# A change to a kernel

A Trainium2 kernel in raw Bass for eight cores. Each change is traced through the code before it is run; then its result is given, and at the end why.

## The inputs

From the reference program:

~~~python
kernel_name = 'mk_prb_d1_jaxref_1024_4d715f'
def setup_inputs(seed: int = 0):
    np.random.seed(seed)
    _w = jnp.asarray
    def _L0_attn_setup():
        import jax, jax.numpy as jnp
        import numpy as np
        NUM_HEADS = 16
        EPS = 1e-05
        key = jax.random.key(seed)
        ks = jax.random.split(key, 9)
        B, S, D = (2, 2048, 1024)
        s = 1.0 / np.sqrt(D)
        return {'x': jax.random.normal(ks[0], (B, S, D), dtype=jnp.float32), 'Wq': jax.random.uniform(ks[1], (D, D), jnp.float32, -s, s), 'bq': jax.random.uniform(ks[2], (D,), jnp.float32, -s, s), 'Wk': jax.random.uniform(ks[3], (D, D), jnp.float32, -s, s), 'bk': jax.random.uniform(ks[4], (D,), jnp.float32, -s, s), 'Wv': jax.random.uniform(ks[5], (D, D), jnp.float32, -s, s), 'bv': jax.random.uniform(ks[6], (D,), jnp.float32, -s, s), 'Wo': jax.random.uniform(ks[7], (D, D), jnp.float32, -s, s), 'bo': jax.random.uniform(ks[8], (D,), jnp.float32, -s, s)}
    _L0_attn_in = _L0_attn_setup()
    def _L0_ffn_setup():
        import jax, jax.numpy as jnp
        import numpy as np
        LN_EPS = 1e-12
        key = jax.random.key(seed)
        ks = jax.random.split(key, 8)
        B, S, H, I, E = (4, 2048, 1024, 4096, 8)
        sH = 1.0 / np.sqrt(H)
        sI = 1.0 / np.sqrt(I)
        return {'hidden_states': jax.random.normal(ks[0], (B, S, H), dtype=jnp.float32), 'Wr': jax.random.uniform(ks[1], (E, H), jnp.float32, -sH, sH), 'W1': jax.random.uniform(ks[2], (E, H, I), jnp.float32, -sH, sH), 'b1': jax.random.uniform(ks[3], (E, I), jnp.float32, -sH, sH), 'Wo': jax.random.uniform(ks[4], (I, H), jnp.float32, -sI, sI), 'bo': jax.random.uniform(ks[5], (H,), jnp.float32, -sI, sI), 'gamma': jnp.ones((H,), jnp.float32), 'beta': jnp.zeros((H,), jnp.float32)}
    _L0_ffn_in = _L0_ffn_setup()
    _d = {
        "L0_attn_x": _L0_attn_in["x"],
        "L0_attn_Wq": _L0_attn_in["Wq"],
        "L0_attn_bq": _L0_attn_in["bq"],
        "L0_attn_Wk": _L0_attn_in["Wk"],
        "L0_attn_bk": _L0_attn_in["bk"],
        "L0_attn_Wv": _L0_attn_in["Wv"],
        "L0_attn_bv": _L0_attn_in["bv"],
        "L0_attn_Wo": _L0_attn_in["Wo"],
        "L0_attn_bo": _L0_attn_in["bo"],
        "L0_ffn_Wr": _L0_ffn_in["Wr"],
        "L0_ffn_W1": _L0_ffn_in["W1"],
        "L0_ffn_b1": _L0_ffn_in["b1"],
        "L0_ffn_Wo": _L0_ffn_in["Wo"],
        "L0_ffn_bo": _L0_ffn_in["bo"],
        "L0_ffn_gamma": _L0_ffn_in["gamma"],
        "L0_ffn_beta": _L0_ffn_in["beta"],
    }
    _x0 = _d["L0_attn_x"]
    _d["L0_attn_x"] = jax.random.normal(jax.random.fold_in(jax.random.key(seed), 1), (4, 4096, 1024), dtype=_x0.dtype)
    del _x0
    return _d
~~~

## The kernel

This version passes the check below. Parts that the changes do not touch are left out, as marked.

~~~python
import numpy as np
import ml_dtypes
from contextlib import ExitStack
import concourse.bass as bass
import concourse.mybir as mybir
from concourse.bass_utils import run_bass_kernel_spmd
F32 = mybir.dt.float32
BF16 = mybir.dt.bfloat16
I32 = mybir.dt.int32
AF = mybir.ActivationFunctionType
ALU = mybir.AluOpType
AX = mybir.AxisListType.X
# ... lines 13 to 17 left out
NP = 8
CAPS = [296, 288, 284, 272, 264, 260, 256, 256]
BASE = [sum(CAPS[:r]) for r in range(NE + 1)]
NSLOT = BASE[NE]
NBLK = NSLOT // 128
NPASS = 8
XA = [(0, 296, 584)[r % 3] for r in range(NE)]
XR = 868
HR = 768
EPS1 = 1e-5
EPS3 = 1e-12
def groups_first():
    out = []
    for k in range(3):
        out.append([("Q", k), ("K", k), ("K", 4 + k), ("V", k), ("NQ", k), ("NK", k),
                    ("V", 4 + k), ("NK", 4 + k)])
# ... lines 34 to 39 stand in the diff
    out += [("NK", i) for i in range(4, 8)] + [("V", 6), ("V", 7)]
    if g == 1:
        out.append(("RT", 0))
    return out
def n_units(kind):
    return 8 if kind in ("Q", "K", "V") else 1
def base_of(g):
    return 32 * g + (1 if g >= 2 else 0)
def index_of(g):
    seq = [x for blk in groups_first() for x in blk] if g == 0 else groups_fill(g)
    return {key: base_of(g) + i for i, key in enumerate(seq)}
# ... lines 51 to 57 stand in the diff
    for i in range(0, len(seq), 2):
        two = tuple(seq[i:i + 2])
        kind = two[0][0]
        for part in range(n_parts(kind)):
            for phase in range(2):
                runs += [(two, part, phase, u) for u in range(n_steps(kind))]
        runs.append(None)
    def spread(rate):
        plan, at, credit = [[] for _ in range(128)], 0, 0.0
        for n in range(124):
            credit = min(credit + rate, 3.0)
            if at < len(runs) and runs[at] is None:
                at += 1
                continue
            while at < len(runs) and runs[at] and credit >= 1 and len(plan[n]) < 2:
                if plan[n] and plan[n][-1][:3] != runs[at][:3]:
                    break
                plan[n].append(runs[at])
                at += 1
                credit -= 1
        return plan, at >= len(runs) - 1
    rate = 1.0
    while not spread(rate)[1]:
        rate += 0.01
    return spread(rate)[0]
def build():
    nc = bass.Bass("TRN2", target_bir_lowering=False)
    x_h = nc.dram_tensor("xseq", [S, D], F32, kind="ExternalInput").ap()
    wq_h = nc.dram_tensor("wq_c", [NP, 128, 1024], F32, kind="ExternalInput").ap()
    wk_h = nc.dram_tensor("wk_c", [NP, 128, 1024], F32, kind="ExternalInput").ap()
# ... lines 88 to 121 left out
    with ctx:
# ... lines 123 to 125 left out
        constf = sb(ctx, "constf", 161, F32)
# ... lines 127 to 133 left out
        four = constf[:, 145:153]
# ... lines 135 to 142 left out
        bn = [part(12) for j in range(2)]
# ... lines 144 to 151 left out
        bnx = part(12)
# ... lines 153 to 159 left out
        mk = part(1)
        msw = part(1)
        msi = sb(ctx, "msi", 1, I32)
# ... lines 163 to 168 stand in the diff
        idxg = sb(ctx, "idxg", NBLK, I32)
        idxs = sb(ctx, "idxs", NBLK, I32)
        st_x = ExitStack()
# ... lines 172 to 175 left out
        O_u = sb(st_a, "O_u", 16 * 1024, BF16)
        wo = sb(st_a, "wo", 8 * 1024, BF16)
# ... lines 178 to 239 left out
        V = [None, None]
        KT[0] = sb(st_b, "KT0", S, BF16)
        QT[0] = sb(st_b, "QT0", T, BF16)
        V[0] = sb(st_b, "V0", 32 * 192, BF16)
# ... lines 244 to 248 left out
        V[1] = sb(st_c, "V1", 32 * 192, BF16)
# ... lines 250 to 253 left out
        xnb = [sb(st_c, f"xnb{j}", D, BF16) for j in range(2)]
        xt = [sb(st_c, f"xt{j}", D, F32) for j in range(6)]
        st_c.close()
# ... lines 257 to 266 stand in the diff
        hT = sb(st_b, "hT", 32 * HR, BF16)
        bo2s = sb(st_b, "bo2s", D, F32)
        w1r += [sb(st_b, f"w1r{j}", 2048, BF16) for j in range(4, 8)]
# ... lines 270 to 277 left out
        fb = [ps(pa, f"fb{j}", 512, F32) for j in range(2)]
# ... lines 279 to 289 left out
        def sem(name):
            return E(nc.semaphore(name))
# ... lines 292 to 294 left out
        s_bos = sem("s_bos")
# ... lines 296 to 312 left out
        s_F = sem("s_F")
        s_E = sem("s_E")
# ... lines 315 to 318 left out
        s_P = sem("s_P")
# ... lines 320 to 323 left out
        s_O = sem("s_O")
# ... lines 325 to 333 left out
        s_wo = sem("s_wo")
# ... lines 335 to 337 left out
        s_op = sem("s_op")
        s_ob = sem("s_ob")
        s_rl = sem("s_rl")
        s_os = sem("s_os")
# ... lines 342 to 347 stand in the diff
        f_lp = sem("f_lp")
        f_ix = sem("f_ix")
        f_g = [sem(f"f_g{j}") for j in range(3)]
# ... lines 351 to 366 left out
        f_all = [f_li, f_lp, f_ix, *f_g, f_T, f_X, *f_w, f_Z, f_G, f_Y, f_Ye, f_x, f_xa, f_be, *f_rb, *f_xg,
                 f_vs, f_sq, f_o, *f_sc]
# ... lines 369 to 380 stand in the diff
                    out_se[f] = n_se
                else:
# ... lines 383 to 389 stand in the diff
                    if (part, phase, u) == (n_parts(two[0][0]) - 1, 1, n_steps(two[0][0]) - 1):
                        at.setdefault(n, []).extend(two)
            done_at.append(at)
# ... lines 393 to 410 left out
        def pe_times():
            at, now = {("T", b): 0.0 for b in range(3)}, 0.0
            for e in range(NE):
                outs = [(b, oc) for b in blocks_of_step(e) for oc in range(32)]
                for ic in range(32):
                    now += CAPS[e] / 300
                    at["Z", e * 32 + ic] = now
                    if ic % 8 == 4 and ic // 8 >= 1 and ic // 8 - 1 < len(loads_of_step(e)):
# ... lines 419 to 428 left out
        def pool_order():
# ... lines 430 to 437 left out
            return [what for _, what in sorted(todo, key=lambda x: x[0])]
# ... lines 439 to 444 left out
        def _(sy):
            for i in range(32):
                row = (i // 2) * 128 + (T if i % 2 else 0)
                if i >= 6:
                    sy.wait_ge(s_np if i % 2 else s_nm, i // 2 - 2)
                sy.dma_start(out=xt[i % 6][:, :], in_=x_h[row:row + 128, :]).then_inc(s_xl[i % 6], 16)
            sy.wait_ge(s_to, 16)
            sy.dma_start(out=iota, in_=iota_c[:, :]).then_inc(s_io, 16)
            sy.wait_ge(s_F, n_groups)
            sy.dma_start(out=bos[:, :], in_=bo_h[:, :]).then_inc(s_bos, 16)
            sy.wait_ge(s_wo2c, 16 * 16)
            for c in range(16):
# ... lines 457 to 469 stand in the diff
            if b >= 3:
                ge.wait_ge(f_T, b - 2)
# ... lines 472 to 496 left out
                out=w1r[k % 8][:, :], out_offset=None, in_=w1bf[:, :],
                in_offset=bass.IndirectOffsetOnAxis(widx[:, k:k + 1], 0)).then_inc(f_w[k % 8], 16)
# ... lines 499 to 506 stand in the diff
                    gp_gather_xe(ge, i)
                elif what == "X":
                    gp_gather_x(ge, i)
                elif what == "SC":
# ... lines 511 to 514 left out
        def _(ge):
# ... lines 516 to 520 left out
            ge.memset(V[0][:, :].rearrange("p (c s) -> p c s", s=192)[:, :, 64:128], 1.0).then_inc(s_ms, 1)
# ... lines 522 to 525 left out
            for t in range(16):
# ... lines 527 to 530 left out
                ge.tensor_scalar(out=xnb[j][:, :], in0=xt[(2 * t + 1) % 6][:, :], scalar1=rsp[j][:, 1:2],
                                 scalar2=nmp[j][:, 1:2], op0=ALU.mult, op1=ALU.add).then_inc(s_np, 1)
# ... lines 533 to 535 left out
            ge.wait_ge(s_np, 16)
            ge.memset(V[1][:, :].rearrange("p (c s) -> p c s", s=192)[:, :, 64:128], 1.0).then_inc(s_ms, 1)
            def cast_w1(k):
# ... lines 539 to 556 stand in the diff
                        ge.dma_start(out=wo[:, lo:lo + 2048], in_=wo_h[:, lo:lo + 2048]).then_inc(s_wo, 16)
            ge.wait_ge(s_ix, 1)
            for r in range(NE):
# ... lines 560 to 565 stand in the diff
                ge.wait_ge(s_xns[j], 16 * 8)
            ge.wait_ge(s_O, 32)
            for j in range(4):
# ... lines 569 to 578 stand in the diff
            with ge.If(n > 1):
                with ge.Fori(1, n) as _p:
                    for j in range(3):
# ... lines 582 to 591 left out
                    ge.wait_ge(f_ix, 1)
# ... lines 593 to 607 left out
        def te_hidden(te, e, ic):
            z = e * 32 + ic
            k = z // 2
            if ic == 0:
                te.wait_ge(f_X, -(-BASE[e + 1] // 128))
            if ic % 2 == 0:
# ... lines 614 to 616 left out
            for kc in range(8):
                lo = kc * XR + XA[e]
                ins = te.matmul(zp[z % 2][:, 0:CAPS[e]],
                                w1r[k % 8][:, kc * 256 + (ic % 2) * 128:kc * 256 + (ic % 2 + 1) * 128],
                                xeT[:, lo:lo + CAPS[e]],
                                start=(kc == 0), stop=(kc == 7))
            ins.then_inc(f_Z, 1)
        def te_out(te, b, ic):
            if ic == 0:
# ... lines 626 to 628 left out
            lo = ic * HR + (b * 128) % HR
            for hb in range(2):
                ins = te.matmul(yp[b % 2][:, hb * 512:(hb + 1) * 512], hT[:, lo:lo + 128],
                                wo2[:, ic * 1024 + hb * 512:ic * 1024 + (hb + 1) * 512],
                                start=(ic == 0), stop=(ic == 31))
            if ic == 31:
                ins.then_inc(f_Y, 1)
# ... lines 636 to 642 stand in the diff
                    te_hidden(te, e, ic)
                    if ic % 8 == 4 and ic // 8 >= 1 and ic // 8 - 1 < len(ins_b):
                        te_block_in(te, ins_b[ic // 8 - 1])
                    for b, oc in outs[ic * len(outs) // 32:(ic + 1) * len(outs) // 32]:
# ... lines 647 to 652 left out
            for hb in range(2):
                for ic in range(32):
                    lo = ic * HR + (b * 128) % HR
                    ins = te.matmul(yp[b % 2][:, hb * 512:(hb + 1) * 512], hT[:, lo:lo + 128],
                                    wo2[:, ic * 1024 + hb * 512:ic * 1024 + (hb + 1) * 512],
                                    start=(ic == 0), stop=(ic == 31))
                ins.then_inc(f_Y, 1)
        @block.tensor
        def _(te):
            def unit(key, u):
                kind, i = key
                f = idx[0][key]
                bank = fb[f % 2]
                w = wqkv[0]
                if u == 0 and f >= 2:
                    if f - 2 in out_ve:
                        te.wait_ge(s_E, out_ve[f - 2])
                    else:
                        te.wait_ge(s_E0, out_se[f - 2])
                if kind in ("Q", "K"):
                    off = 0 if kind == "Q" else 1024
                    ins = te.matmul(bank[:, :], w[:, off + u * 128:off + (u + 1) * 128],
                                    xnT[:, u * S + i * 512:u * S + (i + 1) * 512],
                                    start=(u == 0), stop=(u == 7))
                elif kind == "V":
                    j = u // 2
                    for kc in range((u % 2) * 4, (u % 2) * 4 + 4):
                        tok = (4 * i + j) * 128
                        ins = te.matmul(bank[:, j * 128:(j + 1) * 128],
# ... lines 682 to 684 left out
                else:
                    te.wait_ge(s_sqr, squares_upto(0, key))
                    sl = square_slot(0, key)
                    ins = te.matmul(bank[:, :], bones[:, :], sqq[:, sl * 512:(sl + 1) * 512],
                                    start=True, stop=True)
                if u == n_units(kind) - 1:
                    ins.then_inc(s_F, 1)
            halves = [0]
            def step(g, two, part, phase, u):
                kind = two[0][0]
                last = u == n_steps(kind) - 1
                w = wqkv[g % 2]
                if u == 0:
                    if phase == 0 and part == 0:
                        te.wait_ge(s_E, out_ve[idx[g][two[0]] - 1])
                        if kind in ("NQ", "NK"):
# ... lines 701 to 706 stand in the diff
                    for b, (_, i) in enumerate(two):
                        r0 = 64 * ((b + phase + part) % 2)
                        r1 = r0 + 64
                        if kind in ("Q", "K"):
                            off = (0 if kind == "Q" else 1024) + u * 128
                            ins = te.matmul(fb[b][:, :], w[r0:r1, off:off + 128],
                                            xnT[r0:r1, u * S + i * 512:u * S + (i + 1) * 512],
                                            start=(phase == 0 and u == 0), stop=(phase == 1 and last))
                        elif kind == "V":
                            tok = (4 * i + part) * 128
                            ins = te.matmul(fb[b][:, part * 128:(part + 1) * 128],
# ... lines 718 to 723 stand in the diff
                                            start=(phase == 0), stop=(phase == 1))
                        else:
                            sl = square_slot(g, (kind, i))
                            ins = te.matmul(fb[b][:, :], bones[r0:r1, :], sqq[r0:r1, sl * 512:(sl + 1) * 512],
                                            start=(phase == 0), stop=(phase == 1))
                        if last and phase == 1 and part == n_parts(kind) - 1 and (kind != "V" or k == 7):
                            ins.then_inc(s_F, 1)
                if last and phase == 0:
# ... lines 732 to 734 left out
            first = groups_first()
# ... lines 736 to 792 left out
            def copied(f):
                if f > seen[0]:
                    if f in out_ve:
                        te.wait_ge(s_E, out_ve[f])
# ... lines 797 to 799 left out
            def scores(n):
                g, r = divmod(n, 128)
                qt, c = divmod(r, 32)
                copied(idx[g][("Q", qt)])
                copied(idx[g][("K", c // 4)])
                if n >= 2:
                    te.wait_ge(s_P, n - 1)
# ... lines 807 to 812 left out
            def values(n, rows, h, x):
                c = n % 32
                lo = rows * 64
                first = rows == 0 if h == x else rows == 1
                return te.matmul(acc[h][:, :],
                                 V[(n // 128) % 2][lo:lo + 64, c * 192 + h * 64:c * 192 + h * 64 + 128],
                                 P[n % 6][lo:lo + 64, h * 512:(h + 1) * 512],
                                 start=(c == 0 and first), stop=(c == 31 and not first))
# ... lines 821 to 827 stand in the diff
                                        oneR[h * 64:h * 64 + 64, tt * 128:(tt + 1) * 128],
                                        oneB[h * 64:h * 64 + 64, tt * 3 * NBLK:(tt + 1) * 3 * NBLK],
                                        start=(tt == 0), stop=(tt == 15))
                if k == 3:
                    ins.then_inc(s_lp, 1)
# ... lines 833 to 836 left out
            for key in first[3][6:]:
                project(key)
            for p in range(513):
                n = 2 * p
# ... lines 841 to 847 stand in the diff
                if n + 2 < 1024:
                    te.wait_ge(s_P, n + 1)
                    scores(n + 2)
                if fresh:
                    for two, part, phase, u in plan[0]:
                        step(g + 1, two, part, phase, u)
                    te.wait_ge(s_P, n + 2)
                    scores(n + 3)
                    for two, part, phase, u in plan[1]:
                        step(g + 1, two, part, phase, u)
                    te.wait_ge(s_cp, a // 32)
                if a >= 0:
                    te.wait_ge(s_P, a + 2)
                    copied(idx[a // 128][("V", (a % 32) // 4)])
# ... lines 862 to 867 left out
                if not fresh:
                    for two, part, phase, u in plan[0]:
                        step(g + 1, two, part, phase, u)
                    if n + 3 < 1024:
                        te.wait_ge(s_P, n + 2)
# ... lines 873 to 877 left out
                    values(a + 1, 0, 1 - x, x)
                    values(a + 1, 1, x, x).then_inc(s_V, 1)
# ... lines 880 to 894 stand in the diff
                    for hb in range(2):
                        ins = te.matmul(yp[tt % 2][:, hb * 512:(hb + 1) * 512],
                                        O_u[:, tt * 1024 + g * 128:tt * 1024 + (g + 1) * 128],
                                        wo[:, g * 1024 + hb * 512:g * 1024 + (hb + 1) * 512],
                                        start=(g == 0), stop=(g == 7))
                ins.then_inc(s_op, 1)
# ... lines 901 to 917 left out
        def se_block_in(se, b):
# ... lines 919 to 922 left out
            lo = XA[e] + 128 * b - BASE[e]
# ... lines 924 to 926 left out
            se.activation(out=view[:, :, lo:lo + n], in_=src[:, :, 0:n], func=AF.Copy).then_inc(f_X, 1)
        def se_gelu(se, e, ic):
            z = e * 32 + ic
            se.wait_ge(f_Z, z + 1)
            lo, cap = BASE[e] % HR, CAPS[e]
            n = min(cap, HR - lo)
            bias = b1s[:, e * 32 + ic:e * 32 + ic + 1]
            if n < cap:
                se.activation(out=hT[:, ic * HR:ic * HR + cap - n], in_=zp[z % 2][:, n:cap],
                              func=AF.Gelu, bias=bias)
            se.activation(out=hT[:, ic * HR + lo:ic * HR + lo + n], in_=zp[z % 2][:, 0:n],
                          func=AF.Gelu, bias=bias).then_inc(f_G, 1)
        def se_ffn(se, first):
            for e in range(NE):
                ins_b = loads_of_step(e)
# ... lines 942 to 951 stand in the diff
            for k in range(3):
                j = (NBLK - 3 + k) % 2
# ... lines 954 to 957 left out
        def _(se):
            for dst, src in [(constf, cf_c), (constb, cb_c)]:
# ... lines 960 to 963 left out
            first = groups_first()
            def project(key):
                kind, i = key
                if kind not in ("Q", "K"):
                    return
                f = idx[0][key]
                dst, bias = (QT[0], bqs[:, 0:1]) if kind == "Q" else (KT[0], bks[:, 0:1])
                slot = 0 if kind == "Q" else 1 if i < 4 else 2
                se.wait_ge(s_F, f + 1)
                if i % 4 >= 1:
                    se.wait_ge(s_F, idx[0][{0: ("NQ", i - 1), 1: ("NK", i - 1), 2: ("NK", i - 1)}[slot]] + 1)
                se.activation(out=sqq[:, slot * 512:(slot + 1) * 512], in_=fb[f % 2][:, :],
                              func=AF.Square, bias=bias).then_inc(s_sqr, 1)
                se.activation(out=dst[:, i * 512:(i + 1) * 512], in_=fb[f % 2][:, :],
                              func=AF.Identity, bias=bias).then_inc(s_E0, 1)
            for i in range(20):
# ... lines 980 to 987 left out
                if i >= 8:
                    k, j = divmod(i - 8, 4)
                    for key in first[k][2 * j:2 * j + 2]:
# ... lines 991 to 1008 left out
            for key in first[3]:
                project(key)
            se.wait_ge(s_np, 16)
            for n in range(1024):
# ... lines 1013 to 1016 left out
                    se.wait_ge(s_V, n // 2 - 2)
                se.wait_ge(s_S, n + 1)
# ... lines 1019 to 1035 stand in the diff
                    se_block_in(se, tt - 11)
            o_apply(15)
            n = se.value_load(npi[0:1, 0:1])
# ... lines 1039 to 1045 left out
        def ve_onehot(ve, link, R, B):
# ... lines 1047 to 1053 left out
            ve.tensor_scalar(out=b4[:, :, 1, :], in0=b4[:, :, 0, :], scalar1=rowid, scalar2=None, op0=ALU.mult)
            return ve.tensor_tensor(out=b4[:, :, 2, :], in0=b4[:, :, 0, :],
                                    in1=iota[:, 0:16].unsqueeze(2).to_broadcast([128, 16, NBLK]), op=ALU.mult)
        def ve_lists(ve, link, total, tok, out):
            link(ve.scalar_tensor_tensor(out=tok[:, :], in0=total[:, 2 * NBLK:3 * NBLK], scalar=128.0,
                                         in1=total[:, NBLK:2 * NBLK], op0=ALU.mult, op1=ALU.add))
            link(ve.scalar_tensor_tensor(out=out[:, :], in0=total[:, 0:NBLK], scalar=-float(T), in1=tok[:, :],
                                         op0=ALU.mult, op1=ALU.add))
            link(ve.tensor_scalar(out=idxs[:, :], in0=out[:, :], scalar1=float(T), scalar2=None, op0=ALU.add))
            ve.tensor_copy(out=idxg[:, :], in_=tok[:, :]).then_inc(f_ix, 1)
        def ve_rsqrt(ve, link, out, var):
            link(ve.tensor_scalar(out=out[:, :].bitcast(I32), in0=var[:, :].bitcast(I32),
# ... lines 1066 to 1072 left out
        def ve_x(ve, link, b):
# ... lines 1074 to 1084 left out
            ve.scalar_tensor_tensor(out=xb[b % 3][:, :], in0=xg[j][:, :], scalar=rsx[j][:, :], in1=bo2s[:, :],
                                    op0=ALU.mult, op1=ALU.add).then_inc(f_x, 1)
            ve.wait_ge(f_rb[j], 16 * (b // 2 + 1))
            ve.tensor_tensor(out=rb[j][:, :], in0=rb[j][:, :], in1=xg[j][:, :], op=ALU.add).then_inc(f_xa, 1)
            ve.wait_ge(f_xa, b + 1)
            ve.tensor_tensor(out=rb[j][:, :], in0=rb[j][:, :], in1=bes[:, :], op=ALU.add).then_inc(f_be, 1)
        def ve_ffn(ve, link):
            ve_x(ve, link, 0)
            for b in range(NBLK):
                j = b % 2
                row = xb[b % 3]
                last = b == NBLK - 1
# ... lines 1097 to 1099 left out
                for h in range(2):
                    lo = h * 512
                    if last or h == 0:
                        ve.wait_ge(f_Y, b + 1 + (h if last else 0))
# ... lines 1104 to 1108 left out
                        ve.wait_ge(f_Ye, b + 1 + (h if last else 0))
# ... lines 1110 to 1115 left out
                else:
                    link(ins)
                    link(ve.tensor_scalar(out=sd[j][:, :], in0=mv[j][:, 1:2], scalar1=EPS3, scalar2=None,
                                          op0=ALU.add))
                    ve_rsqrt(ve, link, rs[j], sd[j])
                link(ve.scalar_tensor_tensor(out=row[:, :], in0=row[:, :], scalar=mv[j][:, 0:1],
                                             in1=gas[:, :], op0=ALU.subtract, op1=ALU.mult))
# ... lines 1123 to 1126 left out
                ve.scalar_tensor_tensor(out=row[:, :], in0=row[:, :], scalar=rs[j][:, :],
                                        in1=rb[j][:, :], op0=ALU.mult, op1=ALU.add).then_inc(f_o, 1)
        @block.vector
        def _(ve):
            chain = [0]
            def link(ins):
                ins.then_inc(s_d, 1)
                chain[0] += 1
                ve.wait_ge(s_d, chain[0])
            def copy_out(g, key):
                kind, i = key
                f = idx[g][key]
                bank = fb[(f - base_of(g)) % 2]
                ve.wait_ge(s_F, f + 1)
                if kind == "Q":
                    ve.tensor_scalar(out=QT[g % 2][:, i * 512:(i + 1) * 512], in0=bank[:, :],
                                     scalar1=bqs[:, g:g + 1], scalar2=None, op0=ALU.add).then_inc(s_E, 1)
                elif kind == "K":
                    ve.tensor_scalar(out=KT[g % 2][:, i * 512:(i + 1) * 512], in0=bank[:, :],
                                     scalar1=bks[:, g:g + 1], scalar2=None, op0=ALU.add).then_inc(s_E, 1)
                elif kind == "V":
                    ve.tensor_copy(
# ... lines 1149 to 1154 stand in the diff
                    col = i if kind == "NQ" else 4 + i
                    ve.reduce_max(out=mx[:, col:col + 1], in_=bank[:, :], axis=AX).then_inc(s_E, 1)
            def square(src, lo, hi, slot):
                ve.tensor_tensor(out=sqq[:, slot * 512:slot * 512 + hi - lo], in0=src[:, lo:hi],
                                 in1=src[:, lo:hi], op=ALU.mult).then_inc(s_sqr, 1)
            def bound(g):
                f = max(idx[g][("NK", 7)], idx[g][("NQ", 3)])
                ve.wait_ge(s_E, out_ve[f])
                ve.reduce_max(out=mq[:, :], in_=mx[:, 0:4], axis=AX)
                link(ve.reduce_max(out=mk[:, :], in_=mx[:, 4:12], axis=AX))
                link(ve.tensor_tensor(out=mq[:, :], in0=mq[:, :], in1=mk[:, :], op=ALU.mult))
# ... lines 1166 to 1168 left out
                link(ve.tensor_scalar(out=msi[:, :], in0=mq[:, :].bitcast(I32), scalar1=0.5,
                                      scalar2=532487669.0, op0=ALU.mult, op1=ALU.add))
                if g >= 2:
                    ve.wait_ge(s_P, 128 * (g - 1))
                ve.tensor_scalar(out=negm[g % 2][:, :], in0=msi[:, :].bitcast(F32), scalar1=-0.13125,
                                 scalar2=None, op0=ALU.mult).then_inc(s_ng, 1)
            ve.memset(epsA[:, :], EPS1)
            ve.memset(epsC[:, :], EPS3)
            first = groups_first()
            def prologue(key):
                if key[0] not in ("Q", "K"):
                    copy_out(0, key)
            for i in range(19):
                t = i - 1
                if 0 <= t < 16:
# ... lines 1184 to 1190 left out
                    ve.scalar_tensor_tensor(out=nmp[j][:, :], in0=mean, scalar=-1.0, in1=rsp[j][:, :],
                                            op0=ALU.mult, op1=ALU.mult).then_inc(s_nr, 1)
# ... lines 1193 to 1255 left out
            def slots(step):
                if step == 0:
                    ve.wait_ge(s_E, out_ve[idx[1][("RT", 0)]])
# ... lines 1259 to 1320 left out
                else:
# ... lines 1322 to 1324 left out
                    link(ve.scalar_tensor_tensor(out=srow[:, :], in0=sblk[:, :], scalar=-128.0,
                                                 in1=dsel[:, :], op0=ALU.mult, op1=ALU.add))
                    ve.sem_inc(s_dst, 1)
            def drain(q):
                ve.wait_ge(s_V, 16 * (q + 1))
                if q >= 1:
                    ve.wait_ge(s_O, q)
                ve.tensor_copy(out=stAB[:, :], in_=accAB[:, :]).then_inc(s_cp, 1)
            def divide(q, step):
                g, qt = divmod(q, 4)
                if step == 0:
                    ve.wait_ge(s_cp, q + 1)
                    ve.tensor_copy(out=sums[0:64, :], in_=stA[64:128, :])
                    link(ve.tensor_copy(out=sums[64:128, :], in_=stB[0:64, :]))
                elif step <= 4:
                    lo = (step - 1) * 128
                    link(ve.reciprocal(out=rec[:, lo:lo + 128], in_=sums[:, lo:lo + 128]))
                elif step == 5:
                    ve.tensor_tensor(out=stA[0:64, :], in0=stA[0:64, :], in1=rec[0:64, :], op=ALU.mult)
                    link(ve.tensor_tensor(out=stB[64:128, :], in0=stB[64:128, :], in1=rec[64:128, :],
                                          op=ALU.mult))
                else:
                    view = O_u[:, :].rearrange("p (t g c) -> p t g c", g=8, c=128)
                    ve.tensor_scalar(out=view[0:64, 4 * qt:4 * qt + 4, g, :],
                                     in0=stA[0:64, :].rearrange("p (t c) -> p t c", c=128),
                                     scalar1=bvs[0:64, g:g + 1], scalar2=None, op0=ALU.add)
                    ve.tensor_scalar(out=view[64:128, 4 * qt:4 * qt + 4, g, :],
# ... lines 1352 to 1357 stand in the diff
                ve.wait_ge(s_xns[j], 16 * 8)
            ve.wait_ge(s_nm, 16)
            ve.wait_ge(s_np, 16)
# ... lines 1361 to 1366 left out
            for n in range(1024):
# ... lines 1368 to 1372 left out
                if q >= 1 and c in steps_at:
                    divide(q - 1, steps_at[c])
                if n in slots_at:
                    slots(slots_at[n])
# ... lines 1377 to 1389 stand in the diff
                        if key == ("K", 7):
                            ve.wait_ge(s_E, out_ve[f])
                            square(QT[(g + 1) % 2], 0, 2048, 0)
                        if key == ("NQ", 3):
                            square(KT[(g + 1) % 2], 0, 2048, 0)
                        if key == ("NK", 3):
# ... lines 1396 to 1434 stand in the diff
                with ve.Fori(1, n) as _p:
                    meet(ve)
# ... lines 1437 to 1506 left out
~~~

## The check

Each version is built for the chip and then run in the instruction-level simulator with its race detector on. The run must end, and the outputs must be finite and agree with the reference within bounds. A version can fail by a data race, a semaphore race, a deadlock, NaN or inf, wrong values, a read of memory that it has not written, or a refusal by the build. The simulator fills memory that was never written with NaN and refuses most reads of bytes that still belong to an earlier tile. The race detector takes semaphore waits and drains, with what follows from them, as order. Queue order serves between TensorE's matmuls and transposes, except in the row-tile case below; on another engine it does not order a compute instruction's write after an earlier compute instruction's read, whatever the distance. It also counts as data races, when nothing orders them, two engines on one PSUM bank and 32-partition quadrant, reads included; two matmuls from different row tiles of one tiling mode into one bank and quadrant; and two Pool instructions in which different Q7 cores both read or both write the same 16 partitions, the cores being counted from each operand's start partition. A wait on an engine's compute instruction covers its earlier compute instructions. Most reads of SBUF or PSUM bytes last written under another tensor's name are refused, padding included.

## Change 1, to the kernel above

~~~diff
--- before.py
+++ after.py
@@ -34,6 +34,8 @@
     out.append([("Q", 3), ("K", 3), ("K", 7), ("NQ", 3), ("NK", 3), ("NK", 7), ("V", 3), ("V", 7)])
     return out
 def groups_fill(g):
+    if g == NP:
+        return [("O", i) for i in range(16)]
     out = [("Q", i) for i in range(4)] + [("K", i) for i in range(8)]
     out += [("V", 0), ("V", 1)] + [("NQ", i) for i in range(4)] + [("V", 2), ("V", 3)]
     out += [("NK", i) for i in range(4)] + [("V", 4), ("V", 5)]
@@ -51,7 +53,15 @@
 def n_parts(kind):
     return {"V": 4, "RT": 2}.get(kind, 1)
 def n_steps(kind):
-    return {"Q": 8, "K": 8, "V": 2}.get(kind, 1)
+    return {"Q": 8, "K": 8, "V": 2, "O": 8}.get(kind, 1)
+def output_plan():
+    plan = [[] for _ in range(128)]
+    for tt in range(8):
+        two = (("O", 2 * tt), ("O", 2 * tt + 1))
+        for phase in range(2):
+            for u in range(8):
+                plan[55 + 9 * tt + 4 * phase + u // 2].append((two, 0, phase, u))
+    return plan
 def fill_plan(g):
     seq = groups_fill(g + 1)
     runs = []
@@ -163,6 +173,8 @@
         negm = [part(1) for j in range(2)]
         srow = part(16)
         sblk = part(16)
+        mv8, rs8, nm8 = constf[:, 128:144], constf[:, 145:153], constf[:, 153:161]
+        va4, ta4, tb4 = bnx[:, 0:4], bnx[:, 4:8], bnx[:, 8:12]
         npi = sb(ctx, "npi", 1, I32)
         widx = sb(ctx, "widx", NE * 16, I32)
         bidx = sb(ctx, "bidx", NE, I32)
@@ -257,10 +269,10 @@
         st_b.close()
         st_b = ExitStack()
         rt = [None] * 16
-        for j in range(7, 16):
+        for j in (0, 1, 2, 3, 4, 5, 6, 7, 13):
             rt[j] = sb(st_b, f"rt{j}", D, F32)
         bos = sb(st_b, "bos", D, F32)
-        for j in (5, 6, 4, 0, 1, 2, 3):
+        for j in (14, 15, 12, 8, 9, 10, 11):
             rt[j] = sb(st_b, f"rt{j}", D, F32)
         st_b.close()
         st_b = ExitStack()
@@ -342,6 +354,8 @@
         s_osq = sem("s_osq")
         s_or = sem("s_or")
         s_oa = sem("s_oa")
+        s_or8 = sem("s_or8")
+        s_pa = sem("s_pa")
         s_rs = [sem(f"s_rs{j}") for j in range(3)]
         s_gb = sem("s_gb")
         f_li = sem("f_li")
@@ -369,12 +383,12 @@
         b_in = sem("b_in")
         b_go = sem("b_go")
         b_out = sem("b_out")
-        idx = [index_of(g) for g in range(NP)]
-        plans = [fill_plan(g) for g in range(NP - 1)]
+        idx = [index_of(g) for g in range(NP + 1)]
+        plans = [fill_plan(g) for g in range(NP - 1)] + [output_plan()]
         n_groups = base_of(NP)
         pos_last = {g: max(idx[g].values()) for g in range(NP)}
         out_ve, out_se, n_ve, n_se = {}, {}, 0, 0
-        for g in range(NP):
+        for g in range(NP + 1):
             for key, f in sorted(idx[g].items(), key=lambda kv: kv[1]):
                 if g == 0 and key[0] in ("Q", "K"):
                     n_se += 1
@@ -383,7 +397,7 @@
                     n_ve += 1
                     out_ve[f] = n_ve
         done_at = []
-        for g in range(NP - 1):
+        for g in range(NP):
             at = {}
             for n in range(128):
                 for two, part, phase, u in plans[g][n]:
@@ -457,13 +471,16 @@
                 sy.wait_ge(s_P, 128 * (NP - 1) + 6 * c + 1)
                 sy.dma_start(out=wo2[:, c * 2048:(c + 1) * 2048], in_=wo2bf[c]).then_inc(s_wo2, 16)
             for tt in range(16):
-                sy.wait_ge(s_oa, tt + 1)
-                grp = 0 if tt < 5 else 1 if tt < 12 else 2
+                if tt < 8:
+                    sy.wait_ge(s_pa, tt + 1)
+                else:
+                    sy.wait_ge(s_oa, tt - 7)
+                grp = 0 if 8 <= tt < 12 else 1 if tt <= 12 else 2
                 sy.dma_start(out=res_scr[tt * 128:(tt + 1) * 128, :], in_=rt[tt][:, :]).then_inc(s_rs[grp], 16)
-                if tt == 8:
-                    sy.wait_ge(s_rs[0], 16 * 5)
+                if tt == 14:
+                    sy.wait_ge(s_rs[1], 16 * 9)
                     sy.dma_start(out=bo2s[:, :], in_=bo2_h[:, :]).then_inc(s_gb, 16)
-            sy.wait_ge(s_op, 16)
+            sy.wait_ge(s_op, 8)
             sy.dma_start(out=gas[:, :], in_=ga_h[:, :]).then_inc(s_gb, 16)
             sy.dma_start(out=bes[:, :], in_=be_h[:, :]).then_inc(s_gb, 16)
         def gp_gather_xe(ge, b):
@@ -499,8 +516,9 @@
         def gp_ffn(ge, first):
             for what, i in pool_order():
                 if first and (what, i) == ("X", 0):
-                    ge.wait_ge(s_rs[1], 16 * 7)
-                    ge.wait_ge(s_rs[2], 16 * 4)
+                    ge.wait_ge(s_rs[0], 16 * 4)
+                    ge.wait_ge(s_rs[1], 16 * 9)
+                    ge.wait_ge(s_rs[2], 16 * 3)
                 if what == "W":
                     gp_weights(ge, i)
                 elif what == "XE":
@@ -539,18 +557,23 @@
                 if k >= 4:
                     ge.wait_ge(s_w1c[k % 4], 16 * (k // 4))
                 ge.dma_start(out=w1bf[k * 128:(k + 1) * 128, :], in_=w1_h[k]).then_inc(s_w1c[k % 4], 16)
-            for g in range(NP):
+            def apply_rows(tt):
+                ge.tensor_scalar(out=rt[tt][:, :], in0=rt[tt][:, :], scalar1=rs8[:, tt:tt + 1],
+                                 scalar2=nm8[:, tt:tt + 1], op0=ALU.mult, op1=ALU.add).then_inc(s_pa, 1)
+            for g in range(NP - 1):
                 if g + 2 < NP:
                     ge.wait_ge(s_F, pos_last[g] + 1)
                     load_w(g + 2)
-                for c in range(18):
-                    ge.wait_ge(s_P, 128 * g + 7 * c + 1)
-                    i = 18 * g + c
+                for c in range(21):
+                    i = 21 * g + c
+                    if i >= 144:
+                        break
+                    ge.wait_ge(s_P, 128 * g + 6 * c + 1)
                     if i < 96 and i % 6 == 5:
                         ge.dma_start(out=wo2bf[i // 6], in_=wo2_h[i // 6]).then_inc(s_wo2c, 16)
                     else:
                         cast_w1(i - min((i + 1) // 6, 16))
-                    if g == 2 and c % 4 == 3:
+                    if g == 2 and c % 4 == 3 and c < 16:
                         if c == 3:
                             ge.wait_ge(s_rt, 16)
                         lo = 2048 * (c // 4)
@@ -560,6 +583,9 @@
                 ge.indirect_dma_start(
                     out=b1s[:, r * 32:(r + 1) * 32], out_offset=None, in_=b1_h[:, :],
                     in_offset=bass.IndirectOffsetOnAxis(bidx[:, r:r + 1], 0)).then_inc(s_b1, 16)
+            ge.wait_ge(s_or8, 1)
+            for tt in range(4):
+                apply_rows(tt)
             ge.wait_ge(f_ix, 1)
             n = ge.value_load(npi[0:1, 0:1])
             for j in range(2):
@@ -569,10 +595,13 @@
                 ge.wait_ge(s_w1c[j], 16 * 32)
             for k in range(4):
                 gp_weights(ge, k)
-            ge.wait_ge(s_op, 4)
+            ge.wait_ge(s_F, n_groups + 16)
             for b in range(3):
                 gp_gather_xe(ge, b)
-            ge.wait_ge(s_rs[0], 16 * 5)
+            ge.wait_ge(s_or8, 2)
+            for tt in range(4, 8):
+                apply_rows(tt)
+            ge.wait_ge(s_rs[0], 16 * 4)
             for k in range(4, 8):
                 gp_weights(ge, k)
             gp_ffn(ge, True)
@@ -636,7 +665,7 @@
         def te_ffn(te, first):
             for e in range(NE):
                 if first and e == 1:
-                    te.wait_ge(s_ob, 16)
+                    te.wait_ge(s_ob, 8)
                 outs = [(b, ic) for b in blocks_of_step(e) for ic in range(32)]
                 ins_b = loads_of_step(e)
                 for ic in range(32):
@@ -701,6 +730,10 @@
                             te.wait_ge(s_sqr, squares_upto(g, two[-1]))
                         if kind == "RT":
                             te.wait_ge(s_oh, 1)
+                        if kind == "O":
+                            te.wait_ge(s_wo, 16 * 4)
+                            te.wait_ge(f_ix, 1)
+                            te.wait_ge(s_O, 29 + two[0][1] // 8)
                     elif phase == 1:
                         te.wait_ge(s_H, halves[0])
                 for k in range(u * 4, u * 4 + 4) if kind == "V" else range(1):
@@ -718,6 +751,11 @@
                                             xnT[r0:r1, k * S + tok:k * S + tok + 128],
                                             w[r0:r1, 2048 + k * 128:2048 + (k + 1) * 128],
                                             start=(phase == 0 and k == 0), stop=(phase == 1 and k == 7))
+                        elif kind == "O":
+                            ins = te.matmul(fb[b][:, :],
+                                            O_u[r0:r1, (i // 2) * 1024 + u * 128:(i // 2) * 1024 + (u + 1) * 128],
+                                            wo[r0:r1, u * 1024 + (i % 2) * 512:u * 1024 + (i % 2 + 1) * 512],
+                                            start=(phase == 0 and u == 0), stop=(phase == 1 and last))
                         elif kind == "RT":
                             m = ones if part else up
                             ins = te.matmul(fb[b][:, part * 128:(part + 1) * 128], m[r0:r1, :], oh[r0:r1, :],
@@ -821,7 +859,7 @@
             def lists(k):
                 if k == 0:
                     te.wait_ge(s_li, 1)
-                    te.wait_ge(s_E, n_ve)
+                    te.wait_ge(s_E, out_ve[n_groups - 1])
                 for tt in range(4 * k, 4 * k + 4):
                     for h in range(2):
                         ins = te.matmul(fb[h][:, 0:3 * NBLK],
@@ -841,7 +879,7 @@
                 a = n - 2
                 g, r = divmod(n, 128)
                 x = (p + 1) % 2
-                plan = [plans[g][r], plans[g][r + 1]] if g < NP - 1 else [[], []]
+                plan = [plans[g][r], plans[g][r + 1]] if g < NP else [[], []]
                 if r == 0 and g < NP - 1:
                     te.wait_ge(s_w[(g + 1) % 2], 48 * ((g + 1) // 2 + 1))
                 fresh = a >= 0 and a % 32 == 0 and a > 0
@@ -880,15 +918,15 @@
                 if not fresh:
                     for two, part, phase, u in plan[1]:
                         step(g + 1, two, part, phase, u)
-                if g == NP - 1 and 40 <= r < 48:
-                    lists((r - 40) // 2)
+                if g == NP - 1 and 34 <= r < 42:
+                    lists((r - 34) // 2)
             te.wait_ge(s_wo, 16 * 4)
             te.wait_ge(s_E, n_ve)
             te.wait_ge(s_cp, 32)
-            for tt in range(16):
+            for tt in range(8, 16):
                 te.wait_ge(s_O, 29 + tt // 4)
-                if tt >= 2:
-                    te.wait_ge(s_ob, tt - 1)
+                if tt >= 10:
+                    te.wait_ge(s_ob, tt - 9)
                 else:
                     te.wait_ge(s_P, 1024)
                 for g in range(8):
@@ -942,10 +980,9 @@
                 for ic in range(32):
                     if first and e == 0 and ic == 0:
                         se.wait_ge(s_b1, 16 * NE)
-                        se.wait_ge(s_rs[0], 16 * 5)
-                        se.wait_ge(s_rs[1], 16 * 7)
-                    if first and e == 0 and ic == 13:
-                        se.wait_ge(s_rs[2], 16 * 4)
+                        se.wait_ge(s_rs[1], 16 * 9)
+                    if first and e == 0 and ic == 20:
+                        se.wait_ge(s_rs[2], 16 * 3)
                     se_gelu(se, e, ic)
                     if ic % 8 == 4 and ic // 8 >= 1 and ic // 8 - 1 < len(ins_b):
                         se_block_in(se, ins_b[ic // 8 - 1])
@@ -1019,17 +1056,17 @@
                 se.activation(out=P[n % 6][:, :], in_=sc[n % 2][:, :], func=AF.Exp,
                               bias=negm[g % 2][:, :], scale=0.125).then_inc(s_P, 1)
             def o_apply(tt):
-                se.wait_ge(s_or, tt + 1)
+                se.wait_ge(s_or, tt - 7)
                 se.activation(out=rt[tt][:, :], in_=rt[tt][:, :], func=AF.Identity,
                               bias=nmr[tt % 2][:, :], scale=rs[tt % 2][:, :]).then_inc(s_oa, 1)
-            for tt in range(17):
+            for tt in range(8, 17):
                 if tt < 16:
-                    se.wait_ge(s_ob, tt + 1)
+                    se.wait_ge(s_ob, tt - 7)
                     se.activation(out=rt[tt][:, :], in_=rt[tt][:, :], func=AF.Relu).then_inc(s_rl, 1)
-                if tt >= 2:
+                if tt >= 10:
                     o_apply(tt - 2)
-                if tt >= 1:
-                    se.wait_ge(s_os, tt)
+                if tt >= 9:
+                    se.wait_ge(s_os, tt - 8)
                     se.activation(out=sd[(tt - 1) % 2][:, :], in_=mv[(tt - 1) % 2][:, 1:2], func=AF.Sqrt,
                                   bias=epsA[:, :]).then_inc(s_osq, 1)
                 if 11 <= tt < 14:
@@ -1149,6 +1186,11 @@
                         out=V[g % 2][:, :].rearrange("p (c h d) -> p c h d", h=3, d=64)[
                             :, 4 * i:4 * i + 4, 0:3:2, :],
                         in_=bank[:, :].rearrange("p (c h d) -> p c h d", h=2, d=64)).then_inc(s_E, 1)
+                elif kind == "O":
+                    lo = (i % 2) * 512
+                    ve.wait_ge(s_bos, 16)
+                    ve.tensor_tensor(out=rt[i // 2][:, lo:lo + 512], in0=bank[:, :], in1=bos[:, lo:lo + 512],
+                                     op=ALU.add).then_inc(s_E, 1)
                 elif kind == "RT":
                     ve.tensor_copy(out=pc[:, :], in_=bank[:, 0:256]).then_inc(s_E, 1)
                 else:
@@ -1352,6 +1394,27 @@
                                      in0=stB[64:128, :].rearrange("p (t c) -> p t c", c=128),
                                      scalar1=bvs[64:128, g:g + 1], scalar2=None,
                                      op0=ALU.add).then_inc(s_O, 1)
+            def rows_early(tt):
+                ve.wait_ge(s_E, out_ve[idx[NP]["O", 2 * tt + 1]])
+                link(ve.tensor_scalar(out=rt[tt][:, :], in0=rt[tt][:, :], scalar1=0.0, scalar2=None, op0=ALU.max))
+                ve.bn_stats(out=bn[tt % 2][:, 0:6], in_=rt[tt][:, 0:512])
+                link(ve.bn_stats(out=bn[tt % 2][:, 6:12], in_=rt[tt][:, 512:1024]))
+                link(ve.bn_aggr(out=mv8[:, 2 * tt:2 * tt + 2],
+                                in_=bn[tt % 2][:, :].rearrange("p (c s) -> p c s", s=6)))
+            def roots_early(k):
+                m2 = mv8[:, 8 * k:8 * k + 8].rearrange("p (t s) -> p t s", s=2)
+                out = rs8[:, 4 * k:4 * k + 4]
+                link(ve.tensor_scalar(out=va4, in0=m2[:, :, 1], scalar1=EPS1, scalar2=None, op0=ALU.add))
+                link(ve.tensor_scalar(out=out.bitcast(I32), in0=va4.bitcast(I32),
+                                      scalar1=-0.5, scalar2=1597463007.0, op0=ALU.mult, op1=ALU.add))
+                for _ in range(3):
+                    link(ve.tensor_tensor(out=ta4, in0=out, in1=out, op=ALU.mult))
+                    link(ve.tensor_tensor(out=ta4, in0=ta4, in1=va4, op=ALU.mult))
+                    link(ve.tensor_scalar(out=tb4, in0=ta4, scalar1=-0.5, scalar2=1.5,
+                                          op0=ALU.mult, op1=ALU.add))
+                    link(ve.tensor_tensor(out=out, in0=out, in1=tb4, op=ALU.mult))
+                ve.scalar_tensor_tensor(out=nm8[:, 4 * k:4 * k + 4], in0=m2[:, :, 0], scalar=-1.0, in1=out,
+                                        op0=ALU.mult, op1=ALU.mult).then_inc(s_or8, 1)
             steps_at = {3: 0, 6: 1, 9: 2, 12: 3, 15: 4, 18: 5, 20: 6}
             slots_at = {128 + 32 * (s // 4) + 23 + 2 * (s % 4): s for s in range(18)}
             for j in range(2):
@@ -1377,13 +1440,13 @@
                 if g == NP - 1 and r == 22:
                     ve.wait_ge(s_io, 16)
                     ve_onehot(ve, link, oneR, oneB).then_inc(s_li, 1)
-                if g == NP - 1 and r == 56:
+                if g == NP - 1 and r == 46:
                     ve.wait_ge(s_lp, 1)
                     link(ve.tensor_copy(out=lsum[:, :], in_=fb[0][:, 0:3 * NBLK]))
                     link(ve.tensor_tensor(out=lsum[:, :], in0=lsum[:, :], in1=fb[1][:, 0:3 * NBLK],
                                           op=ALU.add))
                     ve_lists(ve, link, lsum, ltok, lout)
-                if g < NP - 1:
+                if g < NP:
                     for key in done_at[g].get(r, []):
                         copy_out(g + 1, key)
                         f = idx[g + 1][key]
@@ -1396,39 +1459,46 @@
                             square(KT[(g + 1) % 2], 2048, 4096, 0)
                         if key == ("NK", 7):
                             bound(g + 1)
+                        if key[0] == "O" and key[1] % 2 == 1 and key[1] < 15:
+                            rows_early(key[1] // 2)
+                        if key == ("O", 7):
+                            roots_early(0)
             drain(31)
             def o_add(tt):
-                ve.wait_ge(s_op, tt + 1)
+                ve.wait_ge(s_op, tt - 7)
                 ve.tensor_tensor(out=rt[tt][:, :], in0=yp[tt % 2][:, :], in1=bos[:, :],
                                  op=ALU.add).then_inc(s_ob, 1)
             def o_scale(tt):
-                ve.wait_ge(s_osq, tt + 1)
-                if tt >= 2:
-                    ve.wait_ge(s_oa, tt - 1)
+                ve.wait_ge(s_osq, tt - 7)
+                if tt >= 10:
+                    ve.wait_ge(s_oa, tt - 9)
                 link(ve.reciprocal(out=rs[tt % 2][:, :], in_=sd[tt % 2][:, :]))
                 ve.scalar_tensor_tensor(out=nmr[tt % 2][:, :], in0=mv[tt % 2][:, 0:1], scalar=-1.0,
                                         in1=rs[tt % 2][:, :], op0=ALU.mult, op1=ALU.mult).then_inc(s_or, 1)
-            for step in range(5):
+            for step in range(3):
                 divide(31, step)
             ve.wait_ge(s_bos, 16)
-            for tt in range(17):
-                if tt < 16:
+            o_add(8)
+            for step in range(3, 7):
+                divide(31, step)
+            for tt in range(8, 17):
+                if 8 < tt < 16:
                     o_add(tt)
-                if tt == 0:
-                    divide(31, 5)
-                    divide(31, 6)
-                if tt >= 2:
+                if tt == 9:
+                    rows_early(7)
+                    roots_early(1)
+                if tt >= 10:
                     o_scale(tt - 2)
-                if tt >= 1:
+                if tt >= 9:
                     t = tt - 1
-                    ve.wait_ge(s_rl, t + 1)
+                    ve.wait_ge(s_rl, t - 7)
                     ve.bn_stats(out=bn[t % 2][:, 0:6], in_=rt[t][:, 0:512])
                     link(ve.bn_stats(out=bn[t % 2][:, 6:12], in_=rt[t][:, 512:1024]))
                     ve.bn_aggr(out=mv[t % 2][:, :],
                                in_=bn[t % 2][:, :].rearrange("p (c s) -> p c s", s=6)).then_inc(s_os, 1)
             o_scale(15)
             ve.wait_ge(s_gb, 48)
-            ve.wait_ge(s_oa, 16)
+            ve.wait_ge(s_oa, 8)
             n = ve.value_load(npi[0:1, 0:1])
             ve_ffn(ve, link)
             with ve.If(n > 1):
~~~

### Trace

1. The diff, in order.
- `groups_fill(8)` returns 16 "O" units; `n_steps` gives O 8; `output_plan` fills rows 55..125.
- `mv8`, `rs8`, `nm8` lie over `constf` columns 128:144, 145:153, 153:161; `va4`, `ta4`, `tb4` over `bnx`.
- The `rt` order changes around `bos`; new semaphores `s_or8`, `s_pa`.
- SP stores: new waits and groups; `s_op` 16→8.
- Pool: casts 21 per g over 7 groups; `apply_rows` for 0..7; XE gathers wait on `s_F`.
- PE: O branch in `step`; `lists` moved to r=34..41; tail covers tt 8..15.
- ScalarE: counts shifted by 8, gelu gates regrouped.
- VectorE: O copy-out, `rows_early`, `roots_early`, `lists` sum at r=46, shifted tail.

2. Plan indices. The last step of pair tt is at 55+9tt+7: 62 for tt=0, 89 for tt=3, 125 for tt=7, so all fit 128 rows. `base_of(8)` is 257, O i is f=257+i, and the copy-out bank `(f - base_of(g)) % 2` is i%2, equal to `fb[b]` in `step`. At p=512, n=1024, g=8, and `if g < NP` gives empty plans. Indices agree.

3. PSUM banks. Could an O matmul meet the reads of the list sums in `fb`? The first pair waits `s_E` for f=256 and `f_ix` ≥ 1. That increment comes from the last instruction of `ve_lists`, after both linked reads of `fb`. Later pairs wait `s_E` for the previous pair's odd unit. Within a pair, phase 0 and phase 1 use opposite 64-row halves of one bank, and phase 1 waits `s_H`. Each bank's last matmul increments `s_F`, and nothing writes that bank until the copy-out. No conflict there.

4. `lists`. Even r of 34, 36, 38, 40 give k=0..3; k=3 increments `s_lp`; VectorE waits at r=46. `s_li` comes at VectorE r=22. The wait became `out_ve[n_groups - 1]`, which is the old total, since `n_ve` now contains O units that run later; keeping `n_ve` there would have deadlocked.

5. Deadlock between PE and VectorE? tt 0..3 wait `s_O` 29: `divide(28)` step 6 is at c=20, r=52, ahead of r=55. tt 4..7 wait 30: r=84, ahead of r=91. At r=98 the copy-out of pair 4 needs PE's plan[0] of r=98, which in the `fresh` branch precedes `te.wait_ge(s_cp, a // 32)`. Whichever side of the copy-out the drain stands on, PE can issue that step first. No cycle.

6. Where does `rt` land? Nine tiles, then `bos`, keep `bos` at 36864, as before. KT0, QT0, V0 take 8192+4096+12288 = 24576 bytes, exactly rt0..rt5. Group 7 uses index 1, and an O copy-out waits `s_F`, whose matmul follows every group 6 score and value on PE. rt6 and rt7 lie at 24576..32768, whose earlier tenant is in left-out lines. If it is KT1, rt6 covers chunks 0..15, last read by scores r=111, and is written after the r=116 step; rt7 covers chunks 16..31, and the r=125 step is issued after scores 127 (issued at n=124). A different tenant cannot be settled from the print. That is the least certain spot.

7. Tail overlays. hT is 49152 bytes: rt0..7, rt13, bos, rt14, rt15. bo2s lies on rt12, and w1r 4..7 on rt8..11. Group 1 holds 0..7 and 12 (9 stores), group 0 holds 8..11 (4), group 2 holds 13..15 (3). Gelu waits group 1 at ic 0. rt13 begins at 32768; ic 20 ends at 21·1536 = 32256, and ic 21 crosses it, so the wait for group 2 at ic 20 is in time. bo2s waits `s_rs[1]` ≥ 144, w1r 4..7 wait `s_rs[0]` ≥ 64. All closed.

8. `rows_early`. It waits `s_E` for unit 2tt+1, so both halves have landed; relu, the second `bn_stats` and `bn_aggr` are linked. The Trainium skill's VectorE page says the pipeline drain does not make a same-engine read-after-write safe, so these links matter; all are present. Pair 7 is excluded by `key[1] < 15` and handled at tt==9, before `roots_early(1)`. In `roots_early` each step is linked, the last instruction increments `s_or8`. The constants are the usual inverse root seed, three Newton steps, then -mean·rs. Operands are SBUF fp32 tensors, taken through `bitcast(I32)` in the seed.

9. `constf` reuse. Column 144 is skipped, `four` is overwritten. The `slots` end at n = 128+128+23+2 = 281, while `mv8` is first written at r=62 of group 7. Other readers of columns 128:144 and 153:161 are in left-out lines; `ve_onehot` at r=22 is earlier with links between. `bnx`'s visible use follows in the FFN.

10. Pool. `apply_rows(0..3)` waits `s_or8` 1, 4..7 wait 2; both operands are SBUF, written by VectorE before the increment. SP waits `s_pa` tt+1 per store. Casts: 21·7 = 147, broken at 144; `wo2` at i=5..95 is 16 loads, `w1` max is 143-16 = 127. `wo` chunks: c=3, 7, 11, 15 make four, c=19 is shut out. `load_w` needs only g ≤ 5. Does the earlier `b1s` gather, now after s_P 871, hit live bytes? Its placement is left out; no conflict is shown.

11. XE gathers now wait `s_F` ≥ 273, when O_u tiles 0..7 have been read by PE; `s_op` 4 stood for tiles 0..3, so the new wait covers more. `s_O` 32 still precedes. The Pool wait for `s_or8` 2 follows these gathers, so ScalarE's `se_block_in` cannot wait on it in a circle.

12. Tail counters. PE tt=8 waits `s_E` n_ve (VectorE r=125), `s_cp` 32 and `s_O` 31; VectorE does `o_add(8)` after divide steps 0..2, then finishes `divide(31)` before `o_add(9)`, and tt 12..15 need `s_O` 32. PE tt=10 waits `s_ob` 1. VectorE tt=10: `o_scale(8)` waits `s_osq` 1, from ScalarE at tt=9 after `s_os` 1. `s_oa` and `s_ob` end at 8, matching the final waits.

13. Weighing: no certain fault in the printed lines. The riskiest new access is rt6/rt7 written while group 7 attention runs; on the KT1 reading it is closed by `ve.wait_ge(s_F, f + 1)` after the r=116 and r=125 steps. Should that fail, a data race would come first. The forecast is a pass.

Verdict before the run: it passes the check (chance of passing: 75 in 100).

### Result

The version passed the check.

## Why change 1 passed

A near version deadlocked:

~~~text
DeadlockException: Deadlock detected!
simulate(): machine quiescent with 5 timeline(s) still parked — deadlock:
  The program has branches, so an instruction said to be still to come may never run.
  Core 0: PL is stuck at I-752 (EventSemaphore, just before kernel.py:489): s_F (Sem128) is 273 and must be >= 289. Everything found on this core that adds to it has run; PE I-18006 (Matmult, kernel.py:755) is the last in program order.
[cut]
~~~

From that version to this one:

~~~diff
--- before.py
+++ after.py
@@ -596,5 +596,5 @@
             for k in range(4):
                 gp_weights(ge, k)
-            ge.wait_ge(s_F, base_of(NP + 1))
+            ge.wait_ge(s_F, n_groups + 16)
             for b in range(3):
                 gp_gather_xe(ge, b)
~~~

The easy place to break is the Pool gate before the first `gp_gather_xe`. The change replaces `ge.wait_ge(s_op, 4)` with `ge.wait_ge(s_F, n_groups + 16)`, because output row tiles 0 to 7 are now computed inside the attention loop and announced on `s_F`.

The target must not exceed what PE can deliver. `n_groups` is `base_of(NP)` = 257. The new group list adds `[("O", i) for i in range(16)]`, and `step` gives each unit one `ins.then_inc(s_F, 1)`. The total is 257 + 16 = 273, so the gate opens when PE has finished reading the first eight row tiles of `O_u`.

The near version waited for `base_of(NP + 1)` = 32·9 + 1 = 289, as if the output group held 32 units like an attention group. The message matches: Pool stands at `s_F` = 273, needs 289, and PE I-18006, the last increment in program order, has run. Pool therefore never issues the gathers, and the other four timelines park too, likely behind them.

The deciding rule, a wait target above the sum of all increments never clears, is shown by the code's count and the message.

On a chip. No chip run of this version is shown, and a pass in the simulator leaves that open.

The trace in hindsight. The forecast was right. Step 11 decided the place that the near version broke: it took `s_F` ≥ 273 as the point where `O_u` tiles 0..7 have been read. With 257 from step 2 plus 16 units that count is exact, though the trace never set it against the last value PE can reach. No step's conclusion is shown false, but two sentences are inexact. Step 3 speaks of 64-row halves of one bank: `r0:r1` picks rows of the two operands, both phases write the whole of `fb[b][:, :]`, and the wait on `s_H` is what keeps the two row tiles apart. Step 9 calls a use of `bnx` in the FFN visible, but apart from its declaration and the new overlays no printed line uses it.

The riskiest access in step 13 was `rt6`/`rt7`, not this wait. The tenant of their bytes in step 6 is a guess, and steps 9 and 10 rest on left-out lines for the other readers of `constf` and the move of the `b1s` gather. The result settles these three for the checker: no race or bad read was reported.

To carry over. When a wait moves to another semaphore or a shorter group joins a numbering with a fixed stride, add up every increment that can reach that semaphore and compare the sum with the target; a stride formula may overshoot the real total.
